# A change to a kernel

A Trainium2 kernel in raw Bass for eight cores. Each change is traced through the code before it is run; then its result is given, and at the end why.

## The inputs

The reference program's inputs, by name, type and shape, before any split over the cores:

~~~text
x: float32 [16, 512, 512]
ctx_1024: float32 [16, 512, 512]
g_xattn: float32 [1]
g_ffn: float32 [1]
L0_ffn_w1: float32 [2048, 512]
L0_ffn_b1: float32 [2048]
L0_ffn_w2: float32 [512, 2048]
L0_ffn_b2: float32 [512]
~~~

## The kernel

This version passes the check below. Parts that the changes do not touch are left out, as marked.

~~~python
from contextlib import ExitStack
import numpy as np
import concourse.bass as bass
from concourse import mybir
ALU = mybir.AluOpType
ACT = mybir.ActivationFunctionType
F32 = mybir.dt.float32
BF16 = mybir.dt.bfloat16
F16 = mybir.dt.float16
F8 = mybir.dt.float8e4
CORES = 8
P = 128
HEADS = 16
LOCAL = 128
NEG = -1e9
EPS = 1e-5
BLK = 4
DC = 4
GRP = 4
GROUPS = HEADS // GRP
PAIRS = HEADS // 2
HALF = 2
BIG = 3.0e38
ROWS = 3 * (512 // HEADS)
QUERIES = 3
K_DIRECT, Q_DIRECT = 2, 1
PROBS = 3
PE_SUMS = 12
W1_STAGES = 4
W2_PIECES = 16
EXP_LAG = 2
NMAX_LAG = GRP
NMAXT_LAG = GRP + 2
ST_LAG = 8
EXPT_LAG = ST_LAG + 1
SELECT_LAG = EXPT_LAG + GRP - 1
PV_LAG = ST_LAG + 8
ONES_LAG = PV_LAG + 1
PICK_AT = HEADS - GRP + ONES_LAG + 2
SPARE = 3 * P
MAXIMA = slice(512 - P // 2, 512)
LAST_PV = HEADS - GRP + PV_LAG
OUT_COPY_AT = LAST_PV + 1
OUT_AT = LAST_PV + 3
ATTN_AT = OUT_AT
X1_AT = ATTN_AT + 1
STATS2_AT = X1_AT + 1
NORM2_AT = STATS2_AT + 2
XT_AT = NORM2_AT + 1
QT_AT = -20
STATS1_AT, NORM1_AT, Q_HI_AT, Q_LO_AT = QT_AT - 7, QT_AT - 5, QT_AT - 4, QT_AT - 2
KT_AT = -24
K_HI_AT, K_LO_AT = KT_AT - 6, KT_AT - 5
Q_LATER = {1: 11, 2: 8}
FFN_AT = HEADS * (HALF - 1) + XT_AT + 2
FFN1_RATE, FFN2_RATE = 8, 4
WARM_UP = 24
FILLED = range(4, 40)
W1_AT, W1_STEP = 8, 4
W2_AT, W2_STEP = FFN_AT - 4, 2
BULK_AT, BULK_STEP = 16, 8
def window(qb):
    lo, hi = max(0, qb - 1), min(BLK - 1, qb + 1)
    return lo, hi - lo + 1, (lo - qb + 1) * P
def key_due(t, at, blocks):
    return [n for n in range(K_DIRECT, blocks) if t == at + HEADS * n]
def query_due(t, at, blocks):
    return [n for n in range(Q_DIRECT, blocks) if t == at + HEADS * n + Q_LATER.get(n, 0)]
def head(t, lag, blocks):
    s = t - lag
    return [(s // HEADS, s % HEADS, s)] if 0 <= s < HEADS * blocks else []
def unit(t, lag, blocks):
    return [(n, h // GRP, s // GRP) for n, h, s in head(t, lag, blocks) if h % GRP == 0]
def flamingo_block(nc, x, ctx_in, g_xattn, g_ffn, w1t, b1t, w2t, b2, picks, out):
    NB, N, D = x.shape
    FT = w1t.shape[0]
    F = FT * P
    DH = D // HEADS
    SCALE = float(DH) ** -0.5
    BLOCKS = NB * BLK
    HALVES = BLOCKS // HALF
    FFN1_SLOTS = FT * 3 * DC // FFN1_RATE
    FFN2_SLOTS = FT // FFN2_RATE
    FFN_SLOTS = FFN1_SLOTS + HALF * FFN2_SLOTS
    assert N == BLK * P and D == DC * P and F == FT * P and FFN_SLOTS == HALF * HEADS
    def due(t, at):
        return [n for n in range(BLOCKS) if t == HEADS * n + at]
    def ffn1_done_at(s, f):
        return FFN_AT + FFN_SLOTS * s + (3 * DC * (f + 1) - 1) // FFN1_RATE
    def ffn2_done_at(n):
        return FFN_AT + FFN_SLOTS * (n // HALF) + FFN1_SLOTS + FFN2_SLOTS * (n % HALF + 1) - 1
    def sums_on_pe(u):
        return u < PE_SUMS
    def ones_due(t):
        return [u for n, g, u in unit(t, ONES_LAG, BLOCKS) if sums_on_pe(u)]
    def picks_due(t):
        return [n for n in range(BLOCKS) if t == HEADS * n + PICK_AT and sums_on_pe(GROUPS * n)]
    def maxima_due(t, beside_transposed):
        return [(n, g, u) for n, g, u in unit(t, NMAXT_LAG, BLOCKS) if sums_on_pe(u) == beside_transposed]
    T_TILES = [t for t in range(FFN_AT + FFN_SLOTS * HALVES)
               if head(t, ST_LAG, BLOCKS) or ones_due(t) or maxima_due(t, True)]
    S_TILES = [t for t in range(FFN_AT + FFN_SLOTS * HALVES)
               if head(t, 0, BLOCKS) or picks_due(t) or maxima_due(t, False)]
    CLOCK = range(0, FFN_AT + FFN_SLOTS * HALVES + 4)
    with ExitStack() as stack:
        def sb(name, shape, dt):
            return stack.enter_context(nc.sbuf_tensor(name, shape, dt))
        def bank(name):
            return stack.enter_context(nc.psum_tensor(name, [P, 512], F32))
        def sem(name):
            return stack.enter_context(nc.semaphore(name))
        ctx_sb = [sb(f"ctx_sb{b}", [P, BLK, D], F32) for b in range(NB)]
        x1 = [sb(f"x1_{b}", [P, BLK, D], F32) for b in range(NB)]
        norm1 = sb("norm1", [P, D], F32)
        norm2 = sb("norm2", [P, 2, D], F32)
        q_split = sb("q_split", [P, 2, HEADS, 2, DH], F16)
        k_split = sb("k_split", [P, 2, HEADS, 2, DH], F16)
        queries = sb("queries", [P, QUERIES, HEADS, P], F16)
        keys = sb("keys", [P, BLK, HEADS, P], F16)
        packed_k = sb("packed_k", [P, PAIRS, P], F16)
        packed_q = sb("packed_q", [P, PAIRS, P], F16)
        w1_hi = sb("w1_hi", [P, DC, F], F16)
        w1_lo = sb("w1_lo", [P, DC, F], BF16)
        w2_q = sb("w2_q", [P, FT, D], F8)
        xt_hi = sb("xt_hi", [P, DC, 2, HALF, P], F16)
        xt_lo = sb("xt_lo", [P, DC, 2, HALF, P], F16)
        hq = sb("hq", [P, FT, 2, HALF * P], F8)
        masked = sb("masked", [P, 3, 3 * P], F32)
        probs_t = sb("probs_t", [P, PROBS, GRP, 3 * P], F32)
        nmax = sb("nmax", [P, 2, P], F16)
        out_t = sb("out_t", [P, GROUPS * P], F32)
        sums_t = sb("sums_t", [P, GROUPS * P], F32)
        attn = sb("attn", [P, D], F32)
        y16 = sb("y16", [P, HALF, D], F16)
        y = sb("y", [P, HALF, D], F32)
        mask = sb("mask", [P, 3 * P], F32)
        ident = sb("ident", [P, P], F32)
        ident16 = sb("ident16", [P, P], F16)
        ones = sb("ones", [P, DH], F32)
        b1_sb = sb("b1_sb", [P, FT], F32)
        b2_q = sb("b2_q", [P, D], F16)
        gates = sb("gates", [P, 2], F32)
        tg = sb("tg", [P, 2], F32)
        nbias = sb("nbias", [P, BLOCKS * HEADS], F32)
        sums = sb("sums", [P, BLOCKS, HEADS], F32)
        rsum = sb("rsum", [P, HEADS], F32)
        stats1 = sb("stats1", [P, BLOCKS, 6], F32)
        aggr1 = sb("aggr1", [P, BLOCKS, 2], F32)
# ... lines 149 to 158 left out
        o_bank = bank("o_bank")
        m_bank = bank("m_bank")
# ... lines 161 to 173 left out
        k_hi_done, k_lo_done = sem("k_hi_done"), sem("k_lo_done")
        qT_done, q_even, q_odd = sem("qT_done"), sem("q_even"), sem("q_odd")
        kT_done, k_even, k_odd = sem("kT_done"), sem("k_even"), sem("k_odd")
        k_lo_first, kT_first, k_rows_first = sem("k_lo_first"), sem("kT_first"), sem("k_rows_first")
        q_hi_first, q_lo_first, qT_first = sem("q_hi_first"), sem("q_lo_first"), sem("qT_first")
        q_rows_first = sem("q_rows_first")
        k_even_first, k_odd_first = sem("k_even_first"), sem("k_odd_first")
        q_even_first, q_odd_first = sem("q_even_first"), sem("q_odd_first")
        q_packed, k_packed = sem("q_packed"), sem("k_packed")
        q_rows = [sem(f"q_rows{i}") for i in range(QUERIES)]
        k_rows = [sem(f"k_rows{i}") for i in range(BLK)]
        scores_done, max_done, exp_done = sem("scores_done"), sem("max_done"), sem("exp_done")
        nmax_hi_done, nmax_done, sums_done = sem("nmax_hi_done"), sem("nmax_done"), sem("sums_done")
        nmaxT_done, nmax_rows = sem("nmaxT_done"), sem("nmax_rows")
        st_done, expt_done, sel_done, pv_done = sem("st_done"), sem("expt_done"), sem("sel_done"), sem("pv_done")
        sums_copied, sums_picked, rsum_done = sem("sums_copied"), sem("sums_picked"), sem("rsum_done")
        out_copied, outT_done, attn_done, x1_done = sem("out_copied"), sem("outT_done"), sem("attn_done"), sem("x1_done")
        stats2_done, aggr2_done, veps2_done = sem("stats2_done"), sem("aggr2_done"), sem("veps2_done")
        rstd2_done, norm2_done = sem("rstd2_done"), sem("norm2_done")
        xT_done, xt_hi_done, xt_lo_done = sem("xT_done"), sem("xt_hi_done"), sem("xt_lo_done")
        ffn1_done, hq_done, ffn2_done = sem("ffn1_done"), sem("hq_done"), sem("ffn2_done")
        y16_done, y_done = sem("y16_done"), sem("y_done")
        x_rows = x.rearrange("b (t p) d -> (b t) p d", p=P)
        out_rows = out.rearrange("b (t p) d -> (b t) p d", p=P)
        ctx_rows = ctx_in.rearrange("b (t p) d -> (b t) p d", p=P)
        def x1_of(n):
            return x1[n // BLK][:, n % BLK, :]
        def ctx_of(n):
            return ctx_sb[n // BLK][:, n % BLK, :]
        def by_head(rows):
            return rows.rearrange("p (h d) -> p h d", h=HEADS)
        def place(h):
            return h % 2 * PAIRS + h // 2
        def group_of(block, g):
            return block.rearrange("p (o e) t -> p o e t", o=2)[:, :, g * GRP // 2:(g + 1) * GRP // 2, :]
        def nmax_broadcast(tile):
            rows = tile[ROWS:P, MAXIMA].bitcast(F16)
            return rows.unsqueeze(1).unsqueeze(1).broadcast_to([P - ROWS, 2, GRP // 2, P])
        def k_rows_of(n):
            return 16 * sum(1 if i < K_DIRECT else 4 for i in range(n % BLK, n + 1, BLK))
        def q_rows_of(n):
            return 16 * sum(1 if i < Q_DIRECT else 4 for i in range(n % QUERIES, n + 1, QUERIES))
        def xt_of(xt, n):
            return xt[:, :, n // HALF % 2, n % HALF, :]
# ... lines 218 to 222 left out
        def last_select(u):
            return sum(1 for v, _, _ in selects if v <= u)
        def width_of(u):
            return window(u // GROUPS % BLK)[1]
        def w1_tile(f):
            return slice(None), slice(None), slice(f * P, (f + 1) * P)
        def w1_stage(f):
            i = f % W1_STAGES
            quarter = FT // 4
            buffer = (hq[:, (i + 1) * quarter:(i + 2) * quarter].rearrange("p f s t -> p (f s t)") if i < 3
                      else y16[:].rearrange("p t d -> p (t d)"))
            return buffer.bitcast(F32).rearrange("p (c o) -> p c o", c=DC)
        def w2_stage(k):
            return y[:, k % 2, :]
# ... lines 237 to 244 left out
        def split_rows(bank):
            return bank[:].bitcast(F16).rearrange("p (h t) -> p h t", h=PAIRS)
        FIRST, SECOND = slice(0, PAIRS // 2), slice(PAIRS // 2, PAIRS)
        def heads_of(pairs):
            return slice(2 * pairs.start, 2 * pairs.stop)
        def early_bank(kind, n, pairs):
            banks = {("qT", 0): (m_bank, f_bank[1]), ("kT", 0): (o_bank, t_bank[0]), ("kT", 1): (f_bank[0], t_bank[1])}
            return banks[kind, n][0 if pairs == FIRST else 1]
        def even_rows(kind, n, pairs):
            return split_rows(early_bank(kind, n, pairs))[0:2 * DH, pairs]
        def odd_rows(kind, n, pairs):
            return split_rows(early_bank(kind, n, pairs))[2 * DH:4 * DH, pairs]
        def both(block, pairs):
            return block.rearrange("p (o e) t -> p o e t", o=2)[:, :, pairs, :]
        block = stack.enter_context(nc.Block())
        @block.sync
        def _(sp):
            sp.dma_start(x1_of(0), x_rows[0]).then_inc(x_landed[0], 16)
            sp.dma_start(ctx_of(0), ctx_rows[0]).then_inc(ctx_landed[0], 16)
            for n in range(1, BLK):
                sp.dma_start(ctx_of(n), ctx_rows[n]).then_inc(ctx_landed[n], 16)
                if n == 1:
                    sp.wait_ge(ctx_landed[n], 16)
                sp.dma_start(x1_of(n), x_rows[n]).then_inc(x_landed[n], 16)
                if n == 1:
                    for kb in range(2):
# ... lines 271 to 321 left out
        def _(pool):
# ... lines 323 to 337 left out
            def k_lo(n):
                pool.wait_ge(k_hi_done, n + 1)
                for pairs, done in ((FIRST, k_lo_first), (SECOND, k_lo_done)):
                    hs = heads_of(pairs)
                    nc.gpsimd.tensor_tensor(k_split[:, n, hs, 0, :], by_head(ctx_of(n))[:, hs], k_split[:, n, hs, 1, :],
                                            ALU.subtract).then_inc(done, 1)
# ... lines 344 to 347 left out
            for t in CLOCK:
# ... lines 349 to 352 left out
                for n, g, u in unit(t, SELECT_LAG, BLOCKS):
                    pool.wait_ge(expt_done, GRP * (u + 1))
                    for v, col, before in selects:
                        if v == u:
                            corner = probs_t[:, u % PROBS, :, col:col + P]
                            nc.gpsimd.affine_select(out=corner, in_=corner, compare_op=ALU.is_ge, fill=0.0, base=0,
                                                    pattern=[[0, GRP], [-1 if before else 1, P]],
                                                    channel_multiplier=1 if before else -1).then_inc(sel_done, 1)
                for n in due(t, STATS2_AT + 1):
                    pool.wait_ge(veps2_done, n + 1)
# ... lines 363 to 370 left out
                for k in range(W2_PIECES):
                    if t == W2_AT + W2_STEP * k:
                        pool.wait_ge(w2_landed[k % 2], 16 * (k // 2 + 1))
                        nc.gpsimd.tensor_copy(w2_q[:, k, :], w2_stage(k), saturate=False).then_inc(w2_done, 1)
                for f in range(FT):
                    for part in range(2):
# ... lines 377 to 383 left out
        def _(act):
            def k_hi(n):
                act.wait_ge(ctx_landed[n], 16)
                if n >= 2:
                    act.wait_ge(kT_done, n - 1)
                nc.scalar.activation(k_split[:, n % 2, :, 1, :], by_head(ctx_of(n)), ACT.Copy).then_inc(k_hi_done, 1)
            def q_odd_copy(pairs, ready, done):
                act.wait_ge(ready, 1)
                nc.scalar.activation(queries[0:2 * DH, 0, PAIRS:HEADS, :][:, pairs], odd_rows("qT", 0, pairs),
                                     ACT.Copy).then_inc(done, 1)
            def k_odd_copy(n, pairs, ready, done):
                act.wait_ge(ready, n + 1)
                nc.scalar.activation(keys[0:2 * DH, n, PAIRS:HEADS, :][:, pairs], odd_rows("kT", n, pairs),
                                     ACT.Copy).then_inc(done, 1)
            k_hi(0)
            act.wait_ge(norm1_done, 1)
            for pairs, done in ((FIRST, q_hi_first), (SECOND, q_hi_done)):
                hs = heads_of(pairs)
                nc.scalar.activation(q_split[:, 0, hs, 0, :], by_head(norm1[:])[:, hs], ACT.Copy).then_inc(done, 1)
            k_hi(1)
            q_odd_copy(FIRST, qT_first, q_odd_first)
# ... lines 405 to 409 left out
            k_hi(2)
            act.wait_ge(q_even, 1)
            act.wait_ge(q_odd, 1)
            nc.scalar.activation(both(queries[2 * DH:3 * DH, 0], SECOND), both(queries[0:DH, 0], SECOND),
                                 ACT.Copy).then_inc(q_rows[0], 16)
            for n in range(K_DIRECT):
                act.wait_ge(k_even, n + 1)
                act.wait_ge(k_odd, n + 1)
                nc.scalar.activation(both(keys[2 * DH:3 * DH, n], SECOND), both(keys[DH:2 * DH, n], SECOND),
                                     ACT.Copy).then_inc(k_rows[n], 16)
            for t in CLOCK:
                for s in range(HALVES):
                    for f in range(FT):
                        if t == ffn1_done_at(s, f) + 1:
                            act.wait_ge(ffn1_done, s * FT + f + 1)
                            if s == 0 and f in (FT // 4, FT // 2, 3 * FT // 4):
                                act.wait_ge(w1_lo_done, 2 * (FT - W1_STAGES + 4 * f // FT))
                            nc.scalar.activation(hq[:, f, s % 2, :], f_bank[(f + 1) % 2][:, 0:HALF * P], ACT.Relu,
                                                 bias=b1_sb[:, f:f + 1], saturate=False).then_inc(hq_done, 1)
                if t == 12:
                    act.wait_ge(small_in, 64)
                    nc.scalar.activation(tg[:], gates[:], ACT.Tanh).then_inc(gates_ready, 1)
                if t - 1 in T_TILES:
                    tile = t_bank[T_TILES.index(t - 1) % 2]
                    for u in ones_due(t - 1):
                        act.wait_ge(sums_done, u + 1)
                        for n, h, m in head(t - 1, ST_LAG, BLOCKS):
                            act.wait_ge(st_done, m + 1)
                        if u % GROUPS == 0 and u > 0:
                            act.wait_ge(sums_picked, u // GROUPS)
                        nc.scalar.activation(sums_t[:, u % GROUPS * P:(u % GROUPS + 1) * P], tile[:, SPARE:SPARE + P],
                                             ACT.Copy).then_inc(sums_copied, 1)
                    for n, h, m in head(t - 1, ST_LAG, BLOCKS):
                        u, width = m // GRP, window(n % BLK)[1]
                        act.wait_ge(st_done, m + 1)
                        if h % GRP == 0 and u >= PROBS:
                            act.wait_ge(pv_done, u - PROBS + 1)
                            if sums_on_pe(u - PROBS):
                                act.wait_ge(sums_done, u - PROBS + 1)
                        nc.scalar.activation(probs_t[:, u % PROBS, h % GRP, 0:width * P], tile[:, 0:width * P],
                                             ACT.Exp, scale=SCALE).then_inc(expt_done, 1)
                    for n, g, u in maxima_due(t - 1, True):
                        act.wait_ge(nmaxT_done, u + 1)
                        nc.scalar.activation(group_of(queries[ROWS:P, n % QUERIES], g), nmax_broadcast(tile),
                                             ACT.Copy).then_inc(nmax_rows, 1)
                for n, h, m in head(t, EXP_LAG, BLOCKS):
                    if not sums_on_pe(m // GRP):
                        act.wait_ge(max_done, m + 1)
                        scaled = masked[:, m % 3, 0:window(n % BLK)[1] * P]
                        nc.scalar.activation(scaled, scaled, ACT.Exp, bias=nbias[:, m:m + 1], scale=-1.0,
                                             accum_out=sums[:, n, h:h + 1]).then_inc(exp_done, 1)
                for f in range(FT):
                    if t == W1_AT + W1_STEP * f:
                        act.wait_ge(w1_landed[f % W1_STAGES], 16 * (f // W1_STAGES + 1))
                        nc.scalar.activation(w1_hi[w1_tile(f)], w1_stage(f), ACT.Copy).then_inc(w1_hi_done, 1)
                for n in due(t, XT_AT):
                    act.wait_ge(xT_done, n + 1)
                    if n >= 2 * HALF:
                        act.wait_ge(ffn1_done, FT * (n // HALF - 1))
                    nc.scalar.activation(xt_of(xt_hi, n), m_bank[:].rearrange("p (c t) -> p c t", c=DC),
                                         ACT.Copy).then_inc(xt_hi_done, 1)
                for n in query_due(t, Q_HI_AT, BLOCKS):
                    act.wait_ge(norm1_done, n + 1)
                    if n >= 2:
                        act.wait_ge(qT_done, n - 1)
                    nc.scalar.activation(q_split[:, n % 2, :, 0, :], by_head(norm1[:]), ACT.Copy).then_inc(q_hi_done, 1)
                for n in key_due(t, K_HI_AT, BLOCKS):
                    if n > 2:
                        k_hi(n)
        @block.vector
        def _(dve):
            def q_even_copy(pairs, ready, done):
                dve.wait_ge(ready, 1)
                nc.vector.tensor_copy(queries[0:2 * DH, 0, 0:PAIRS, :][:, pairs], even_rows("qT", 0, pairs)).then_inc(done, 1)
            def k_even_copy(n, pairs, ready, done):
                dve.wait_ge(ready, n + 1)
                nc.vector.tensor_copy(keys[0:2 * DH, n, 0:PAIRS, :][:, pairs], even_rows("kT", n, pairs)).then_inc(done, 1)
            def q_third_rows(pairs, even, odd, done, by):
                dve.wait_ge(even, 1)
                dve.wait_ge(odd, 1)
                nc.vector.tensor_copy(both(queries[2 * DH:3 * DH, 0], pairs), both(queries[0:DH, 0], pairs)).then_inc(done, by)
            def k_third_rows(n, pairs, even, odd, done, by):
                dve.wait_ge(even, n + 1)
                dve.wait_ge(odd, n + 1)
                nc.vector.tensor_copy(both(keys[2 * DH:3 * DH, n], pairs), both(keys[DH:2 * DH, n], pairs)).then_inc(done, by)
            dve.wait_ge(x_landed[0], 16)
            nc.vector.bn_stats(stats1[:, 0, :], x1_of(0)).then_inc(stats1_done, 1)
            dve.wait_ge(stats1_done, 1)
            nc.vector.bn_aggr(aggr1[:, 0, :], stats1[:, 0, :]).then_inc(aggr1_done, 1)
# ... lines 499 to 501 left out
            nc.vector.tensor_scalar(norm1[:], x1_of(0), aggr1[:, 0, 0:1],
                                    rstd1[:, 0:1], ALU.subtract, ALU.mult).then_inc(norm1_done, 1)
            dve.wait_ge(norm1_done, 1)
            for pairs, ready, done in ((FIRST, q_hi_first, q_lo_first), (SECOND, q_hi_done, q_lo_done)):
# ... lines 506 to 516 left out
            for t in CLOCK:
                for n in key_due(t, KT_AT + 1, BLOCKS):
                    dve.wait_ge(kT_done, n + 1)
                    if n > K_DIRECT:
                        dve.wait_ge(k_rows[(n - 1) % BLK], k_rows_of(n - 1))
                    nc.vector.tensor_copy(packed_k[:], split_rows(m_bank)
                        ).then_inc(k_packed, 1)
                for n in query_due(t, QT_AT + 1, BLOCKS):
                    dve.wait_ge(qT_done, n + 1)
                    if n > Q_DIRECT:
                        dve.wait_ge(q_rows[(n - 1) % QUERIES], q_rows_of(n - 1))
                    nc.vector.tensor_copy(packed_q[:], split_rows(m_bank)
                        ).then_inc(q_packed, 1)
                if t == 0:
                    dve.wait_ge(consts_ready, 8)
                if t == 14:
                    dve.wait_ge(small_in, 64)
                    nc.vector.tensor_copy(b2_q[:], norm2[:, 1, :]).then_inc(b2_ready, 1)
                for n in due(t, OUT_COPY_AT):
                    dve.wait_ge(pv_done, GROUPS * (n + 1))
                    if n > 0:
                        dve.wait_ge(outT_done, n)
                    nc.vector.tensor_copy(out_t[:], o_bank[:]).then_inc(out_copied, 1)
                for n in due(t, STATS2_AT):
                    dve.wait_ge(x1_done, n + 1)
                    nc.vector.bn_stats(stats2[:, n, :], x1_of(n)).then_inc(stats2_done, 1)
                    dve.wait_ge(stats2_done, n + 1)
                    nc.vector.bn_aggr(aggr2[:, n, :], stats2[:, n, :]).then_inc(aggr2_done, 1)
                    dve.wait_ge(aggr2_done, n + 1)
                    nc.vector.tensor_scalar(veps2[:, n:n + 1], aggr2[:, n, 1:2], EPS, None, ALU.add).then_inc(veps2_done, 1)
                for n in due(t, NORM2_AT):
                    dve.wait_ge(rstd2_done, n + 1)
                    if n >= 2:
                        dve.wait_ge(xT_done, n - 1)
                    nc.vector.tensor_scalar(norm2[:, n % 2, :], x1_of(n), aggr2[:, n, 0:1],
                                            rstd2[:, n:n + 1], ALU.subtract, ALU.mult).then_inc(norm2_done, 1)
                for n in range(BLOCKS):
                    if t == ffn2_done_at(n) + 1:
# ... lines 555 to 563 left out
                for n, g, u in unit(t, NMAX_LAG, BLOCKS):
                    if not sums_on_pe(u):
                        dve.wait_ge(max_done, GRP * (u + 1))
                        dve.wait_ge(nmaxT_done, u - 1)
                        nc.vector.tensor_scalar(nmax[:, u % 2, ROWS:ROWS + GRP], nbias[:, GRP * u:GRP * (u + 1)], 1 / SCALE, None,
                                                ALU.mult).then_inc(nmax_hi_done, 1)
                if t in S_TILES:
                    tile = s_bank[S_TILES.index(t) % 2]
                    for n, h, m in head(t, 0, BLOCKS):
# ... lines 573 to 576 left out
                            if m == 0:
                                dve.wait_ge(nmax_ready, 1)
                            if h % GRP == 0 and u >= 2:
                                dve.wait_ge(nmaxT_done, u - 1)
                            scale, least = -1.0, nmax[:, u % 2, ROWS + h % GRP:ROWS + h % GRP + 1]
                        else:
                            if not sums_on_pe((m - 3) // GRP):
                                dve.wait_ge(exp_done, m - 3 - PE_SUMS * GRP + 1)
                            scale, least = -SCALE, nbias[:, m:m + 1]
                        nc.vector.tensor_tensor_reduce(masked[:, m % 3, 0:width * P], tile[:, 0:width * P],
                                                       mask[:, col:col + width * P], scale, BIG, ALU.add, ALU.min,
                                                       accum_out=least).then_inc(max_done, 1)
                    for n, g, u in maxima_due(t, False):
                        dve.wait_ge(nmaxT_done, u + 1)
                        nc.vector.tensor_copy(group_of(queries[ROWS:P, n % QUERIES], g), nmax_broadcast(tile)).then_inc(nmax_rows, 1)
                    for n in picks_due(t):
                        dve.wait_ge(sums_picked, n + 1)
                        if n > 0:
                            dve.wait_ge(attn_done, n)
                        nc.vector.reciprocal(rsum[:], tile[:, SPARE:SPARE + HEADS]).then_inc(rsum_done, 1)
                if t in range(K_DIRECT):
                    k_even_copy(t, SECOND, kT_done, k_even)
                for n in due(t, ATTN_AT):
                    if not sums_on_pe(GROUPS * n):
                        dve.wait_ge(attn_done, n)
                        dve.wait_ge(exp_done, HEADS * (n + 1) - GRP * PE_SUMS)
                        nc.vector.reciprocal(rsum[:], sums[:, n, :]).then_inc(rsum_done, 1)
                    dve.wait_ge(rsum_done, n + 1)
                    dve.wait_ge(outT_done, n + 1)
                    if n > 0:
                        dve.wait_ge(x1_done, n)
                    nc.vector.tensor_tensor(by_head(attn[:]), by_head(m_bank[:]),
                                            rsum[:].unsqueeze(2).broadcast_to([P, HEADS, DH]), ALU.mult).then_inc(attn_done, 1)
                for n in due(t, X1_AT):
                    dve.wait_ge(attn_done, n + 1)
                    if n == 0:
                        dve.wait_ge(gates_ready, 1)
                    nc.vector.scalar_tensor_tensor(out=x1_of(n), in0=attn[:], scalar=tg[:, 0:1], in1=x1_of(n),
                                                   op0=ALU.mult, op1=ALU.add).then_inc(x1_done, 1)
                for n in range(BLOCKS):
                    if t == ffn2_done_at(n) + 2:
                        dve.wait_ge(y16_done, n + 1)
                        if n >= HALF:
                            dve.wait_ge(stored[n % HALF], 16 * (n // HALF))
                        nc.vector.scalar_tensor_tensor(out=y[:, n % HALF, :], in0=y16[:, n % HALF, :], scalar=tg[:, 1:2],
                                                       in1=x1_of(n), op0=ALU.mult, op1=ALU.add).then_inc(y_done, 1)
                for n in query_due(t, STATS1_AT, BLOCKS):
                    dve.wait_ge(x_landed[n], 16)
                    nc.vector.bn_stats(stats1[:, n, :], x1_of(n)).then_inc(stats1_done, 1)
                for n in query_due(t, STATS1_AT, BLOCKS):
                    dve.wait_ge(stats1_done, n + 1)
                    nc.vector.bn_aggr(aggr1[:, n, :], stats1[:, n, :]).then_inc(aggr1_done, 1)
                    dve.wait_ge(aggr1_done, n + 1)
                    nc.vector.tensor_scalar(veps1[:, n:n + 1], aggr1[:, n, 1:2], EPS, None, ALU.add).then_inc(veps1_done, 1)
                for n in query_due(t, NORM1_AT, BLOCKS):
                    dve.wait_ge(rstd1_done, n + 1)
                    dve.wait_ge(q_lo_done, n)
                    nc.vector.tensor_scalar(norm1[:], x1_of(n), aggr1[:, n, 0:1],
                                            rstd1[:, n:n + 1], ALU.subtract, ALU.mult).then_inc(norm1_done, 1)
                for n, g, u in unit(t, NMAX_LAG, BLOCKS):
                    if not sums_on_pe(u):
                        dve.wait_ge(nmax_hi_done, u - PE_SUMS + 1)
                        nc.vector.scalar_tensor_tensor(out=nmax[:, u % 2, ROWS + GRP:ROWS + 2 * GRP], in0=nbias[:, GRP * u:GRP * (u + 1)],
                                                       scalar=1 / SCALE, in1=nmax[:, u % 2, ROWS:ROWS + GRP], op0=ALU.mult,
                                                       op1=ALU.subtract).then_inc(nmax_done, 1)
        @block.tensor
        def _(pe):
            pe.wait_ge(consts_ready, 6)
            def wait_m_bank(i):
                if i == 0:
                    pe.wait_ge(q_even_first, 1)
                    pe.wait_ge(q_odd_first, 1)
                else:
                    _, _, kind, n = jobs[i - 1]
                    if kind == "kT":
                        pe.wait_ge(k_packed, n - K_DIRECT + 1)
                    elif kind == "qT":
                        pe.wait_ge(q_packed, n - Q_DIRECT + 1)
                    elif kind == "out":
                        pe.wait_ge(attn_done, n + 1)
                    else:
                        pe.wait_ge(xt_lo_done, n + 1)
            def wait_t_bank(k):
                if k < 2:
                    pe.wait_ge(k_even, k + 1)
                    pe.wait_ge(k_odd, k + 1)
                else:
                    for _, _, m in head(T_TILES[k - 2], ST_LAG, BLOCKS):
                        pe.wait_ge(expt_done, m + 1)
                    for u in ones_due(T_TILES[k - 2]):
                        pe.wait_ge(sums_copied, u + 1)
                    for _, _, u in maxima_due(T_TILES[k - 2], True):
                        pe.wait_ge(nmax_rows, u + 1)
            def transpose_maxima(tile, u):
                nc.tensor.transpose(tile[:, MAXIMA].bitcast(F16), nmax[:, u % 2, :], ident16[:]).then_inc(nmaxT_done, 1)
            def transpose_pairs(to, split, pairs=slice(0, PAIRS)):
                for pair in range(pairs.start, pairs.stop):
                    last = nc.tensor.transpose(split_rows(to)[:, pair],
                                               split[:, 2 * pair:2 * pair + 2].rearrange("p h a d -> p (h a d)"), ident16[:])
                return last
            def m_bank_jobs(t, place):
                for i, (at, when, kind, n) in enumerate(jobs):
# ... lines 679 to 681 left out
                    if kind == "kT":
                        pe.wait_ge(k_lo_done, n + 1)
                        transpose_pairs(m_bank, k_split[:, n % 2]).then_inc(kT_done, 1)
                    elif kind == "qT":
                        pe.wait_ge(q_lo_done, n + 1)
                        transpose_pairs(m_bank, q_split[:, n % 2]).then_inc(qT_done, 1)
                    else:
                        if kind == "out":
                            pe.wait_ge(out_copied, n + 1)
                        else:
                            pe.wait_ge(norm2_done, n + 1)
                        src = out_t[:] if kind == "out" else norm2[:, n % 2, :]
                        for c in range(DC):
                            last = nc.tensor.transpose(m_bank[:, c * P:(c + 1) * P], src[:, c * P:(c + 1) * P], ident[:])
                        last.then_inc(outT_done if kind == "out" else xT_done, 1)
            def ffn(t, part):
                s, n = divmod(t - FFN_AT, FFN_SLOTS)
                if not 0 <= s < HALVES:
                    return
                if n < FFN1_SLOTS:
                    for k in range(part * FFN1_RATE // 2, (part + 1) * FFN1_RATE // 2):
# ... lines 703 to 716 left out
                        if i == 3 * DC - 1:
                            last.then_inc(ffn1_done, 1)
                else:
                    tb, n = divmod(n - FFN1_SLOTS, FFN2_SLOTS)
# ... lines 721 to 730 left out
                    if f == FT - 1:
                        last.then_inc(ffn2_done, 1)
            for _ in range(WARM_UP):
                nc.tensor.matmul(f_bank[1][:, 0:P], ident[:], ident[:], start=True, stop=True)
# ... lines 735 to 743 left out
            for t in CLOCK:
# ... lines 745 to 754 left out
                for n, h, m in head(t, ST_LAG, BLOCKS):
# ... lines 756 to 761 left out
                    for j in range(width):
                        last = nc.tensor.matmul(tile[:, j * P:(j + 1) * P], keys[:, lo + j, place(h), :],
                                                queries[:, n % QUERIES, place(h), :], start=True, stop=True)
                    last.then_inc(st_done, 1)
                if t in FILLED:
                    if t == FILLED.start:
                        pe.wait_ge(q_even, 1)
                        pe.wait_ge(q_odd, 1)
                    nc.tensor.matmul(f_bank[1][:], ident16[:], ident16[:].unsqueeze(1).broadcast_to([P, 4, P]),
                                     start=True, stop=True)
                if t in S_TILES:
                    k = S_TILES.index(t)
                    tile = s_bank[k % 2]
                    if k >= 2:
                        for n, h, m in head(S_TILES[k - 2], 0, BLOCKS):
                            pe.wait_ge(max_done, m + 1)
                        for n in picks_due(S_TILES[k - 2]):
                            pe.wait_ge(rsum_done, n + 1)
                        for _, _, u in maxima_due(S_TILES[k - 2], False):
                            pe.wait_ge(nmax_rows, u + 1)
                    for _, _, u in maxima_due(t, False):
                        pe.wait_ge(nmax_done, u - PE_SUMS + 1)
                        transpose_maxima(tile, u)
                    for n in picks_due(t):
                        pe.wait_ge(sums_copied, GROUPS * (n + 1))
                        for g in range(GROUPS):
                            last = nc.tensor.matmul(tile[:, SPARE + g * GRP:SPARE + (g + 1) * GRP], sums_t[:, g * P:(g + 1) * P],
                                                    ident[:, 0:P:DH], start=True, stop=True)
                        last.then_inc(sums_picked, 1)
                for n, h, m in head(t, 0, BLOCKS):
                    b, qb = divmod(n, BLK)
                    lo, width, _ = window(qb)
                    if m == 0:
                        pe.wait_ge(q_rows_first, 1)
                        pe.wait_ge(k_rows_first, K_DIRECT)
                    if h == (HEADS // 2 if n == 0 else 0):
                        pe.wait_ge(q_rows[n % QUERIES], q_rows_of(n))
                        for kb in range(0 if qb == 0 else qb + 1, lo + width):
                            pe.wait_ge(k_rows[kb], k_rows_of(b * BLK + kb))
                    nc.tensor.matmul(tile[:, 0:width * P], queries[0:ROWS, n % QUERIES, place(h), :],
                                     keys[0:ROWS, lo:lo + width, place(h), :], start=True, stop=True).then_inc(scores_done, 1)
                if t < FILLED.start:
                    nc.tensor.matmul(o_bank[:], ident16[:], ident16[:].unsqueeze(1).broadcast_to([P, 4, P]),
                                     start=True, stop=True)
# ... lines 806 to 810 left out
                for n, g, u in unit(t, PV_LAG, BLOCKS):
# ... lines 812 to 814 left out
                    if g == 0 and n > 0:
                        pe.wait_ge(out_copied, n)
                    for step, j in enumerate([own, *(i for i in range(width) if i != own)]):
                        if step > 0:
                            pe.wait_ge(sel_done, last_select(u) - width + 1 + step)
                        for h4 in range(GRP):
                            at = (g * GRP + h4) * DH
                            last = nc.tensor.matmul(o_bank[h4 * DH:(h4 + 1) * DH, g * P:(g + 1) * P],
                                                    ctx_sb[n // BLK][:, lo + j, at:at + DH],
                                                    probs_t[:, u % PROBS, h4, j * P:(j + 1) * P],
                                                    start=(step == 0), stop=(step == width - 1))
                    last.then_inc(pv_done, 1)
                for u in ones_due(t + 1):
                    k = T_TILES.index(t + 1)
# ... lines 829 to 831 left out
                    for j in range(width_of(u)):
                        for h4 in range(GRP):
                            last = nc.tensor.matmul(t_bank[k % 2][h4 * DH:(h4 + 1) * DH, SPARE:SPARE + P], ones[:],
                                                    probs_t[:, u % PROBS, h4, j * P:(j + 1) * P],
                                                    start=(j == 0), stop=(j == width_of(u) - 1))
                    last.then_inc(sums_done, 1)
def kernel(**inputs):
    import concourse.bacc as bacc
# ... lines 840 to 857 left out
    for name, a in arrays.items():
        shape = (per_core,) + a.shape[1:] if name in own else a.shape
        args.append(nc.dram_tensor(f"in_{name}", shape, mybir.dt.from_np(a.dtype), kind="ExternalInput").ap())
    args.append(nc.dram_tensor("out_y", (per_core,) + arrays["x"].shape[1:], F32, kind="ExternalOutput").ap())
# ... lines 862 to 864 left out
        rows = slice(c * per_core, (c + 1) * per_core)
# ... lines 866 to 869 left out
~~~

## The check

Each version is built for the chip and then run in the instruction-level simulator with its race detector on. The run must end, and the outputs must be finite and agree with the reference within bounds. A version can fail by a data race, a semaphore race, a deadlock, NaN or inf, wrong values, a read of memory that it has not written, or a refusal by the build. The simulator fills memory that was never written with NaN and refuses most reads of bytes that still belong to an earlier tile.

## Change 1, to the kernel above

~~~diff
--- before.py
+++ after.py
@@ -36,12 +36,12 @@
 SELECT_LAG = EXPT_LAG + GRP - 1
 PV_LAG = ST_LAG + 8
 ONES_LAG = PV_LAG + 1
-PICK_AT = HEADS - GRP + ONES_LAG + 2
+RSUM_AT = HEADS - GRP + ONES_LAG + 2
 SPARE = 3 * P
 MAXIMA = slice(512 - P // 2, 512)
 LAST_PV = HEADS - GRP + PV_LAG
-OUT_COPY_AT = LAST_PV + 1
-OUT_AT = LAST_PV + 3
+OUT_COPY_AT = LAST_PV + 3
+OUT_AT = LAST_PV + 4
 ATTN_AT = OUT_AT
 X1_AT = ATTN_AT + 1
 STATS2_AT = X1_AT + 1
@@ -93,14 +93,12 @@
         return u < PE_SUMS
     def ones_due(t):
         return [u for n, g, u in unit(t, ONES_LAG, BLOCKS) if sums_on_pe(u)]
-    def picks_due(t):
-        return [n for n in range(BLOCKS) if t == HEADS * n + PICK_AT and sums_on_pe(GROUPS * n)]
     def maxima_due(t, beside_transposed):
         return [(n, g, u) for n, g, u in unit(t, NMAXT_LAG, BLOCKS) if sums_on_pe(u) == beside_transposed]
     T_TILES = [t for t in range(FFN_AT + FFN_SLOTS * HALVES)
                if head(t, ST_LAG, BLOCKS) or ones_due(t) or maxima_due(t, True)]
     S_TILES = [t for t in range(FFN_AT + FFN_SLOTS * HALVES)
-               if head(t, 0, BLOCKS) or picks_due(t) or maxima_due(t, False)]
+               if head(t, 0, BLOCKS) or maxima_due(t, False)]
     CLOCK = range(0, FFN_AT + FFN_SLOTS * HALVES + 4)
     with ExitStack() as stack:
         def sb(name, shape, dt):
@@ -130,6 +128,7 @@
         nmax = sb("nmax", [P, 2, P], F16)
         out_t = sb("out_t", [P, GROUPS * P], F32)
         sums_t = sb("sums_t", [P, GROUPS * P], F32)
+        rsum_t = sb("rsum_t", [P, GROUPS * P], F32)
         attn = sb("attn", [P, D], F32)
         y16 = sb("y16", [P, HALF, D], F16)
         y = sb("y", [P, HALF, D], F32)
@@ -186,7 +185,7 @@
         nmax_hi_done, nmax_done, sums_done = sem("nmax_hi_done"), sem("nmax_done"), sem("sums_done")
         nmaxT_done, nmax_rows = sem("nmaxT_done"), sem("nmax_rows")
         st_done, expt_done, sel_done, pv_done = sem("st_done"), sem("expt_done"), sem("sel_done"), sem("pv_done")
-        sums_copied, sums_picked, rsum_done = sem("sums_copied"), sem("sums_picked"), sem("rsum_done")
+        sums_copied, rsum_done = sem("sums_copied"), sem("rsum_done")
         out_copied, outT_done, attn_done, x1_done = sem("out_copied"), sem("outT_done"), sem("attn_done"), sem("x1_done")
         stats2_done, aggr2_done, veps2_done = sem("stats2_done"), sem("aggr2_done"), sem("veps2_done")
         rstd2_done, norm2_done = sem("rstd2_done"), sem("norm2_done")
@@ -436,7 +435,7 @@
                         for n, h, m in head(t - 1, ST_LAG, BLOCKS):
                             act.wait_ge(st_done, m + 1)
                         if u % GROUPS == 0 and u > 0:
-                            act.wait_ge(sums_picked, u // GROUPS)
+                            act.wait_ge(rsum_done, u // GROUPS)
                         nc.scalar.activation(sums_t[:, u % GROUPS * P:(u % GROUPS + 1) * P], tile[:, SPARE:SPARE + P],
                                              ACT.Copy).then_inc(sums_copied, 1)
                     for n, h, m in head(t - 1, ST_LAG, BLOCKS):
@@ -536,7 +535,11 @@
                     dve.wait_ge(pv_done, GROUPS * (n + 1))
                     if n > 0:
                         dve.wait_ge(outT_done, n)
-                    nc.vector.tensor_copy(out_t[:], o_bank[:]).then_inc(out_copied, 1)
+                    if sums_on_pe(GROUPS * n):
+                        dve.wait_ge(rsum_done, n + 1)
+                        nc.vector.tensor_tensor(out_t[:], o_bank[:], rsum_t[:], ALU.mult).then_inc(out_copied, 1)
+                    else:
+                        nc.vector.tensor_copy(out_t[:], o_bank[:]).then_inc(out_copied, 1)
                 for n in due(t, STATS2_AT):
                     dve.wait_ge(x1_done, n + 1)
                     nc.vector.bn_stats(stats2[:, n, :], x1_of(n)).then_inc(stats2_done, 1)
@@ -589,29 +592,36 @@
                     for n, g, u in maxima_due(t, False):
                         dve.wait_ge(nmaxT_done, u + 1)
                         nc.vector.tensor_copy(group_of(queries[ROWS:P, n % QUERIES], g), nmax_broadcast(tile)).then_inc(nmax_rows, 1)
-                    for n in picks_due(t):
-                        dve.wait_ge(sums_picked, n + 1)
+                for n in due(t, RSUM_AT):
+                    if sums_on_pe(GROUPS * n):
+                        dve.wait_ge(sums_copied, GROUPS * (n + 1))
                         if n > 0:
-                            dve.wait_ge(attn_done, n)
-                        nc.vector.reciprocal(rsum[:], tile[:, SPARE:SPARE + HEADS]).then_inc(rsum_done, 1)
+                            dve.wait_ge(out_copied, n)
+                        nc.vector.reciprocal(rsum_t[:], sums_t[:]).then_inc(rsum_done, 1)
                 if t in range(K_DIRECT):
                     k_even_copy(t, SECOND, kT_done, k_even)
                 for n in due(t, ATTN_AT):
                     if not sums_on_pe(GROUPS * n):
-                        dve.wait_ge(attn_done, n)
+                        if GROUPS * n > PE_SUMS:
+                            dve.wait_ge(attn_done, n - PE_SUMS // GROUPS)
                         dve.wait_ge(exp_done, HEADS * (n + 1) - GRP * PE_SUMS)
                         nc.vector.reciprocal(rsum[:], sums[:, n, :]).then_inc(rsum_done, 1)
-                    dve.wait_ge(rsum_done, n + 1)
-                    dve.wait_ge(outT_done, n + 1)
-                    if n > 0:
-                        dve.wait_ge(x1_done, n)
-                    nc.vector.tensor_tensor(by_head(attn[:]), by_head(m_bank[:]),
-                                            rsum[:].unsqueeze(2).broadcast_to([P, HEADS, DH]), ALU.mult).then_inc(attn_done, 1)
+                        dve.wait_ge(rsum_done, n + 1)
+                        dve.wait_ge(outT_done, n + 1)
+                        if GROUPS * n > PE_SUMS:
+                            dve.wait_ge(x1_done, n)
+                        nc.vector.tensor_tensor(by_head(attn[:]), by_head(m_bank[:]),
+                                                rsum[:].unsqueeze(2).broadcast_to([P, HEADS, DH]), ALU.mult).then_inc(attn_done, 1)
                 for n in due(t, X1_AT):
-                    dve.wait_ge(attn_done, n + 1)
                     if n == 0:
                         dve.wait_ge(gates_ready, 1)
-                    nc.vector.scalar_tensor_tensor(out=x1_of(n), in0=attn[:], scalar=tg[:, 0:1], in1=x1_of(n),
+                    if sums_on_pe(GROUPS * n):
+                        dve.wait_ge(outT_done, n + 1)
+                        rows = m_bank[:]
+                    else:
+                        dve.wait_ge(attn_done, n + 1 - PE_SUMS // GROUPS)
+                        rows = attn[:]
+                    nc.vector.scalar_tensor_tensor(out=x1_of(n), in0=rows, scalar=tg[:, 0:1], in1=x1_of(n),
                                                    op0=ALU.mult, op1=ALU.add).then_inc(x1_done, 1)
                 for n in range(BLOCKS):
                     if t == ffn2_done_at(n) + 2:
@@ -652,8 +662,10 @@
                         pe.wait_ge(k_packed, n - K_DIRECT + 1)
                     elif kind == "qT":
                         pe.wait_ge(q_packed, n - Q_DIRECT + 1)
+                    elif kind == "out" and sums_on_pe(GROUPS * n):
+                        pe.wait_ge(x1_done, n + 1)
                     elif kind == "out":
-                        pe.wait_ge(attn_done, n + 1)
+                        pe.wait_ge(attn_done, n + 1 - PE_SUMS // GROUPS)
                     else:
                         pe.wait_ge(xt_lo_done, n + 1)
             def wait_t_bank(k):
@@ -775,19 +787,11 @@
                     if k >= 2:
                         for n, h, m in head(S_TILES[k - 2], 0, BLOCKS):
                             pe.wait_ge(max_done, m + 1)
-                        for n in picks_due(S_TILES[k - 2]):
-                            pe.wait_ge(rsum_done, n + 1)
                         for _, _, u in maxima_due(S_TILES[k - 2], False):
                             pe.wait_ge(nmax_rows, u + 1)
                     for _, _, u in maxima_due(t, False):
                         pe.wait_ge(nmax_done, u - PE_SUMS + 1)
                         transpose_maxima(tile, u)
-                    for n in picks_due(t):
-                        pe.wait_ge(sums_copied, GROUPS * (n + 1))
-                        for g in range(GROUPS):
-                            last = nc.tensor.matmul(tile[:, SPARE + g * GRP:SPARE + (g + 1) * GRP], sums_t[:, g * P:(g + 1) * P],
-                                                    ident[:, 0:P:DH], start=True, stop=True)
-                        last.then_inc(sums_picked, 1)
                 for n, h, m in head(t, 0, BLOCKS):
                     b, qb = divmod(n, BLK)
                     lo, width, _ = window(qb)
~~~

### Trace

1. Hunks in the diff's order.
- Constants: `PICK_AT` becomes `RSUM_AT`, `OUT_COPY_AT` goes from `LAST_PV + 1` to `LAST_PV + 3`, and `OUT_AT` from `LAST_PV + 3` to `LAST_PV + 4`.
- `picks_due` goes, along with its term in `S_TILES`.
- New SBUF tensor `rsum_t`, [128, 512] F32. Semaphore `sums_picked` is removed.
- ScalarE: the guard on reusing `sums_t` now waits on `rsum_done`.
- VectorE out copy: for blocks with sums on PE it waits for `rsum_done` and multiplies `o_bank` by `rsum_t` into `out_t`.
- VectorE: the reciprocal of the picked sums in an s_bank becomes a reciprocal of `sums_t` into `rsum_t`, at `RSUM_AT`.
- VectorE attention: the `attn` product stays only for the later blocks. X1 reads `m_bank` directly for the first ones. Counts of `attn_done` are shifted.
- TensorE: `wait_m_bank` waits on `x1_done` or a shifted `attn_done`. The picking matmuls and their waits go.

2. The constants. `ST_LAG` = 8, `PV_LAG` = 16, `ONES_LAG` = 17. `RSUM_AT` = 16 - 4 + 17 + 2 = 31. `LAST_PV` = 16 - 4 + 16 = 28. `OUT_COPY_AT` = 28 + 3 = 31. `OUT_AT` = `ATTN_AT` = 32, `X1_AT` = 33, `STATS2_AT` = 34, `NORM2_AT` = 36, `XT_AT` = 37, `FFN_AT` = 16 + 37 + 2 = 55, `W2_AT` = 51. The assertion needs FFN_SLOTS = 32: FT*12/8 + 2*(FT/4) = 2*FT, so FT = 16, which the shift does not touch. `RSUM_AT` and `OUT_COPY_AT` name the same slot, 16n + 31.

3. Space. `rsum_t` adds 512 * 4 = 2048 bytes per partition. With NB = 2 the large printed tensors are ctx_sb 16 KiB, x1 16, queries 12, keys 16, w1 32, w2_q 8, hq 8, probs_t 18, and the rest of the printed list brings it to roughly 175 KiB. Some `sb` lines are left out, so the total cannot be formed exactly, but the growth is small against about 208 KiB usable.

4. Operands of the new instructions. `nc.vector.tensor_tensor(out_t[:], o_bank[:], rsum_t[:], ALU.mult)` has one PSUM input and one SBUF input. The Trainium skill's page on PSUM allows a VectorE instruction at most one tensor input from PSUM, so this is legal. `scalar_tensor_tensor` in X1 has in0 = `m_bank` (PSUM), in1 = `x1_of(n)` (SBUF), and an SBUF pointer scalar, all starting at partition 0. This is also one PSUM tensor. Outputs are SBUF F32.

5. Layout of the new product. PV writes `o_bank[h4 * DH:(h4 + 1) * DH, g * P:(g + 1) * P]`: partition is head in group and feature, column is group and query. The sums matmul writes `t_bank[...][h4 * DH:(h4 + 1) * DH, SPARE:SPARE + P]` with `ones` of DH columns, so every row of a head's 32 holds that head's sum per query. ScalarE copies it to `sums_t` column block `u % GROUPS`. With DH = 32, four heads fill 128 partitions, and four groups fill 512 columns. Are all bytes of `sums_t` written before the reciprocal? `dve.wait_ge(sums_copied, GROUPS * (n + 1))` asks for 4 at n = 0, so all four blocks are in. Elementwise multiplication before the transpose is the right normalisation.

6. Order on VectorE in slot t = 31, n = 0. Within `for t in CLOCK`, the body runs `for n in due(t, OUT_COPY_AT)` right after the `t == 14` block. The reciprocal, `for n in due(t, RSUM_AT)`, stands after the whole `if t in S_TILES` section, so later in the same trip. At t = 31 the queue holds, in order:
- `dve.wait_ge(pv_done, 4)`;
- (n = 0, so no `outT_done` wait);
- `dve.wait_ge(rsum_done, 1)`;
- the product into `out_t`, incrementing `out_copied`;
- the S tile's `tensor_tensor_reduce` for head 15 of block 1 (t = 31);
- `dve.wait_ge(sums_copied, 4)`;
- `nc.vector.reciprocal(rsum_t[:], sums_t[:]).then_inc(rsum_done, 1)`.
Can `rsum_done` be 1 at the third item?

7. Who increments `rsum_done`? The printed sites are two, both in the VectorE program: the reciprocal at `RSUM_AT`, and the reciprocal at `ATTN_AT` under `if not sums_on_pe(GROUPS * n)`. For n = 0, GROUPS * n = 0 < 12, so the second does not run. Its first trip is n = 3, at t = 48 + 32 = 80. The first trip of the `RSUM_AT` site is t = 31 and no earlier slot, since `due` gives n only where t == 16n + 31. No trip before slot 31 issues either. Could another engine do it? ScalarE, TensorE and VectorE only wait on it in the printed lines. Left-out lines exist, but the former `dve.wait_ge(rsum_done, n + 1)` counted exactly one increment per block from the printed reciprocals. An extra unseen increment would have broken that count, so none is assumed.

8. Does the wait block the later reciprocal? `dve.wait_ge` sits in VectorE's own instruction stream, and that engine has one stream with one program counter; the Trainium skill's PSUM page calls its queue strict FIFO. The reciprocal behind the wait is not reached. So VectorE waits at slot 31 for an increment that only its own later instruction makes.

9. Does the former version have this shape? There `OUT_COPY_AT` was 29 and waited on no `rsum_done`. The reciprocal sat at slot 31 and its consumer was the attention product at `ATTN_AT` = 31, placed below it in the same body. The new consumer is above the producer, so the old order gives no cover.

10. Effect on the others. `out_copied` stays 0, so TensorE's `out` job stops at `pe.wait_ge(out_copied, n + 1)`. ScalarE's copy for u = 4 stops at `act.wait_ge(rsum_done, 1)`. Neither can release VectorE.

11. Remaining places, briefly. In `wait_m_bank`, block 3 waits for `attn_done` ≥ 3 + 1 - 3 = 1, which is the first `attn` product of block 3. X1 uses the same count. The first attention reciprocal skips the `attn_done` wait where GROUPS * n = 12 is not above 12, and nothing has used `rsum` before it. `rsum_t` reuse waits on `out_copied` ≥ n. With `picks_due` gone, the dropped `rsum_done` wait on an s_bank has no reader left to protect. `jobs` and parts of `m_bank_jobs` are left out, so placement of the moved out job cannot be checked there. No fault shows in these counts.

12. Weighing. Everything issued before slot 31 is as before, apart from S tile bookkeeping that first matters at slot 31, so no earlier race or wrong read is seen. The self-wait of step 8 holds on every schedule and comes first. The forecast is that the version hangs, with VectorE stopped at `dve.wait_ge(rsum_done, 1)` in front of its own reciprocal.

Verdict before the run: it deadlocks (chance of passing: 2 in 100).

### Result

The version deadlocked.

~~~text
DeadlockException: Deadlock detected!
simulate(): machine quiescent with 29 timeline(s) still parked — deadlock:
  core 0 I-120: parked on SemWait { wait: SyncWait { sync_type: semaphore, id: 133, ant_name: Some("w1_lo_done"), wait_mode: sem_ge_imm, wait_value: Some(16), wait_reg: None }, receive_overhead_ns: 0 }
  core 0 I-1411: parked on SemWait { wait: SyncWait { sync_type: semaphore, id: 185, ant_name: Some("rsum_done"), wait_mode: sem_ge_imm, wait_value: Some(1), wait_reg: None }, receive_overhead_ns: 7 }
  core 0 I-2523: parked on SemWait { wait: SyncWait { sync_type: semaphore, id: 186, ant_name: Some("out_copied"), wait_mode: sem_ge_imm, wait_value: Some(1), wait_reg: None }, receive_overhead_ns: 29 }
  core 0 I-316: parked on SemWait { wait: SyncWait { sync_type: semaphore, id: 144, ant_name: Some("k_hi_done"), wait_mode: sem_ge_imm, wait_value: Some(5), wait_reg: None }, receive_overhead_ns: 35 }
[cut]
~~~

## Trying a fix

Steps 6 to 8 found this fault. I-1411, parked on rsum_done for 1, is VectorE before its product; I-2523, on out_copied for 1, fits TensorE's out job or next PV group. The message is cut. The reciprocal must be issued earlier; RSUM_AT one slot sooner does that.

~~~diff
--- before.py
+++ after.py
@@ -37,5 +37,5 @@
 PV_LAG = ST_LAG + 8
 ONES_LAG = PV_LAG + 1
-RSUM_AT = HEADS - GRP + ONES_LAG + 2
+RSUM_AT = HEADS - GRP + ONES_LAG + 1
 SPARE = 3 * P
 MAXIMA = slice(512 - P // 2, 512)
~~~

RSUM_AT becomes 30, so the reciprocals stand in slots 30, 46 and 62, before the products in 31, 47 and 63. The fourth sums copy is in ScalarE's slot 30 and rests on TensorE's slots 28 and 29, which need nothing later from VectorE. Reuse of rsum_t and sums_t keeps its waits. The remaining risk is the moved out job, whose list is left out: a second fault there could have been hidden. The printed counts hold. Chance of passing: 88 in 100.

The patched version passed the check.

The run confirms that the reciprocal in slot 30 clears the deadlock, and that no second fault in the moved out job shows; the patched version was not run on a chip. The patch cures the fault and gives up no part of the change. VectorE now meets the wait for the fourth sums copy ahead of slot 31's reduction. Placing the `RSUM_AT` loop above the out-copy loop in slot 31 is another place to mend, not run.

## Why change 1 failed

The rule comes from the code and the message: a wait in an engine's own stream cannot be met by an increment that the same stream issues later. The Trainium skill adds that VectorE's queue is strict FIFO. Before the change, body order protected these lines: the reciprocal stood above its consumer in slot 31. A chip would hang as well, because no schedule reaches the increment.

The trace in hindsight. The forecast was right. Steps 6 to 8 decided it, by order within slot 31.

Step 10 is false in "ScalarE's copy for u = 4 stops at `act.wait_ge(rsum_done, 1)`". That copy first waits for `sums_done` ≥ 5. TensorE issues those sums at the end of slot 32, behind the PV wait `pe.wait_ge(out_copied, n)` with value 1. ScalarE therefore cannot get past the `sums_done` wait. The message names no engine, but this leaves VectorE's wait before the product as the only printed one that can be parked on `rsum_done` for 1.

Step 10 also names only the `out` job, although the PV wait for block 1 has the same value.

Step 7 guessed that an unseen extra increment "would have broken that count"; a `wait_ge` would still pass. The message settles that none came. Step 7 also says that "ScalarE, TensorE and VectorE only wait on it". VectorE holds both increments, and the diff removes TensorE's only printed wait on `rsum_done`.

Step 12 says that everything issued before slot 31 is as before, apart from S tile bookkeeping. Block 0's out copy, which stood in slot 29, has also left that slot for 31. Step 11 could not check the moved out job; the patched version passed with it at `OUT_AT` = 32.

To carry over. When a consumer gains a wait on a count made by the same engine, write out that engine's instructions for the first slot in body order, and check that the increment is issued above the wait, since equal slot constants do not give that order.
